# A change to a kernel

A Trainium2 kernel in raw Bass. Each change is traced through the code before it is run; then its result is given, and at the end why.

## The inputs

From the reference program:

~~~python
kernel_name = 'mk_flamingo_gated_d2_seqx_r8_9a874c'
~~~

The reference program's inputs, by name, type and shape:

~~~text
x: float32 [16, 64, 256]
ctx_512: float32 [16, 64, 64]
g_xattn: float32 [2]
g_ffn: float32 [2]
L0_ffn_wq_gate: int32 [704, 256]
L0_ffn_s_gate: float32 [704]
L0_ffn_wq_up: int32 [704, 256]
L0_ffn_s_up: float32 [704]
L0_ffn_wq_down: int32 [256, 704]
L0_ffn_s_down: float32 [256]
L1_xattn_Wc: float32 [256, 256]
L1_xattn_bc: float32 [256]
L1_ffn_gate_w: float32 [32, 256]
L1_ffn_w_gate_proj: float32 [32, 96, 256]
L1_ffn_w_up_proj: float32 [32, 96, 256]
L1_ffn_w_down_proj: float32 [32, 256, 96]
~~~

## The kernel

This version passes the check below. Parts that the changes do not touch are left out, as marked.

~~~python
from contextlib import ExitStack
import concourse.bass as bass
from concourse import mybir
ALU = mybir.AluOpType
ACT = mybir.ActivationFunctionType
AX = mybir.AxisListType
F32 = mybir.dt.float32
F32R = mybir.dt.float32r
I32 = mybir.dt.int32
P = 128
DM = 256
KC = DM // P
TT = 8
TOK = TT * P
HT = TT // 2
BATCH = 16
SEQ = 64
KEYS = 64
G = 4
# ... lines 20 to 39 left out
QT = TT // QP
# ... lines 41 to 50 left out
BACK = ((2, 3, 2, 3), (2, 3, 6, 0))
TWO = 12
X_TWO = 2
ALONE = 15
BESIDE = {0: (((0, 15),), ((0, 16),)), 1: (((0, 17),), ()), 2: (((0, 18),), ((0, 19),)), 3: (((0, 20),), ()),
          4: (((0, 21),), ()), 5: (((0, 22),), ()),
          6: (((0, 23),), ((0, 24),)), 7: (((0, 25),), ()), 8: (((0, 26),), ((0, 27),)), 9: (((0, 28),), ()),
          10: (((0, 29),), ()), 11: (((0, 30),), ()),
# ... lines 59 to 70 stand in the diff
    return next(p for p, (a, b) in enumerate(PASS) if a <= s < b)
def first(s):
    return s == PASS[pass_of(s)][0]
def last(s):
    return s + 1 == PASS[pass_of(s)][1]
def tokens(p):
    return slice(p * QTOK, (p + 1) * QTOK) if p < QP else slice((p - QP) * BLK, (p - QP + 1) * BLK)
def tiles(p):
# ... lines 79 to 87 left out
        self.eng, self.sem, self.n = eng, sem, 0
# ... lines 89 to 92 left out
    def wait(self, value=None):
# ... lines 94 to 97 left out
class Attention:
    def __init__(self, layer, kv_heads, vbd, sb, sem):
        self.layer, self.hk = layer, kv_heads
        self.d = DM // G // kv_heads
        self.ns = kv_heads * KEYS
        self.npair = kv_heads // 2
        self.units = 4 if layer == 0 else 2
        self.total = self.units * TT
        self.scale = float(self.d) ** -0.5
        self.vbd = vbd
        n = f"a{layer}_"
        self.kmask = sb(n + "kmask", [P, kv_heads])
# ... lines 110 to 116 stand in the diff
        self.q_split = sem(n + "q_split")
        self.q_transposed = sem(n + "q_transposed")
        self.q_ready = sem(n + "q_ready")
        self.scored = sem(n + "scored")
        self.sub_done = sem(n + "sub_done")
        self.p_ready = sem(n + "p_ready")
        self.pt_done = sem(n + "pt_done")
        self.pts_ready = sem(n + "pts_ready")
        self.av_done = sem(n + "av_done")
        self.y_done = sem(n + "y_done")
        self.x_done = sem(n + "x_done")
        self.xb_ready = sem(n + "xb_ready")
        self.yt_done = sem(n + "yt_done")
# ... lines 130 to 135 stand in the diff
        self.xh_ready = sem(n + "xh_ready")
        self.xl_ready = sem(n + "xl_ready")
        self.chain = sem(n + "chain")
    def tile(self, n):
        return n // self.units
    def values_of(self, pair, b):
        at = (pair * BATCH + b) * VW
        return self.vbd[:, at:at + VW]
    def diagonal(self, half, start, step, n):
        size = BATCH * VW
# ... lines 146 to 172 left out
class Feed:
    def __init__(self, sem):
# ... lines 175 to 186 left out
        self.h_split = sem(n + "h_split")
# ... lines 188 to 206 left out
def build(nc, x_in, ctx_t, ctx_in, g_xattn, g_ffn, w0, s_gate, s_up, s_down, wc_t, bc, gate_t, w1, ident_in,
          kmask0, kmask1, sel_in, out):
    with ExitStack() as stack:
        def sb(name, shape, dt=F32):
            return stack.enter_context(nc.sbuf_tensor(name, shape, dt))
        def sem(name):
            return stack.enter_context(nc.semaphore(name))
        kbd = sb("kbd", [P, RING, 2, 2, 512], F32R)
        vbd0 = sb("vbd0", [P, 4 * BATCH * VW + VPAD])
        vbd1 = sb("vbd1", [P, 2 * BATCH * VW + VPAD])
        A = [Attention(0, 8, vbd0, sb, sem), Attention(1, 4, vbd1, sb, sem)]
        F = Feed(sem)
# ... lines 219 to 221 left out
        ctx_k = sb("ctx_k", [P, BATCH, KEYS])
        kh = sb("kh", [P, BATCH, KEYS], F32R)
        kl = sb("kl", [P, BATCH, KEYS])
        ctx_v = sb("ctx_v", [P, BATCH, 64])
        tg = sb("tg", [P, 4])
        sg = sb("sg", [P, F0])
        su = sb("su", [P, F0])
        sgh = sb("sgh", [P, F0])
        suh = sb("suh", [P, F0])
        sd = sb("sd", [P, KC])
        sdt = sb("sdt", [P, KC])
        wc = sb("wc", [P, KC, DM])
        bcb = sb("bcb", [P, DM])
        gw = sb("gw", [P, KC, EXPERTS])
        gwh = sb("gwh", [P, KC, EXPERTS], F32R)
        gwl = sb("gwl", [P, KC, EXPERTS], F32R)
        neghalf = sb("neghalf", [P, TT])
        one = sb("one", [P, 1])
        stats = sb("stats", [P, TT, 6])
# ... lines 241 to 251 stand in the diff
        qt = sb("qt", [P, 2, 2, G, SEQ], F32R)
        mx = sb("mx", [P, 2, 8])
        dt_ = sb("dt_", [P, 2, 512])
        pt = sb("pt", [P, 2, 512])
        pts = sb("pts", [P, 2, 4, P])
        rc = sb("rc", [P, 2, 16])
        yt = sb("yt", [P, 2, DM])
        yts = sb("yts", [P, KC, P])
        xh = sb("xh", [P, KC, TOK], F32R)
        xl = sb("xl", [P, KC, TOK], F32R)
        wraw = sb("wraw", [P, WRAW, WPACK])
        wrawi = wraw[:].bitcast(I32)
        wf = sb("wf", [P, 2, WPACK])
        wh = sb("wh", [P, SLOTS, WPACK], F32R)
        wl = sb("wl", [P, SLOTS, WPACK], F32R)
        s_t = sb("s_t", [P, 2, BLK])
        t_t = sb("t_t", [P, 2, BLK])
        h_t = sb("h_t", [P, 2, BLK])
# ... lines 270 to 276 stand in the diff
        top = sb("top", [P, HT, TOPK])
        esum = sb("esum", [P, HT])
        sel_raw = ot[0:2 * EXPERTS].rearrange("p k n -> p (k n)")
        sel = sb("sel", [2 * EXPERTS, QUADS * P], F32R)
        wts = sb("wts", [2 * EXPERTS, 2, BLK], F32R)
        bank = [stack.enter_context(nc.psum_tensor(f"bank{i}", [P, 512], F32)) for i in range(8)]
        x_loaded = [sem("x_loaded0"), sem("x_loaded1")]
        k_loaded = [sem("k_loaded0"), sem("k_loaded1")]
        m_loaded = sem("m_loaded")
        v_loaded = sem("v_loaded")
        i_loaded = sem("i_loaded")
        g_loaded = sem("g_loaded")
        w_const = sem("w_const")
        neg_ready = sem("neg_ready")
        tanh_ready = sem("tanh_ready")
        kh_ready = sem("kh_ready")
        kl_ready = sem("kl_ready")
        v_zeroed = [sem("v_zeroed0"), sem("v_zeroed1")]
# ... lines 295 to 300 stand in the diff
            b = slice(2 * t, 2 * t + 2)
            shape = [P, 2, a.hk, KEYS]
            part = kh[:].bitcast(F32) if r == 0 else kl[:]
            slot = (a.layer * TT + t) % RING
            return ops.tensor_tensor(kbd[:, slot, r, :, 0:a.ns].rearrange("p b (h t) -> p b h t", t=KEYS),
                                     part[:, b, :].unsqueeze(2).to_broadcast(shape),
                                     a.kmask[:].unsqueeze(1).unsqueeze(3).to_broadcast(shape), ALU.mult
                                     ).then_inc(ready, 1)
# ... lines 309 to 313 left out
        def _(sp):
# ... lines 315 to 318 left out
            for half in range(2):
                sp.dma_start(ctx_k[64 * half:64 * half + 64, 0:4], kt[:, 0:4]).then_inc(k_loaded[0], 16)
            sp.dma_start(A[0].kmask[:], kmask0).then_inc(m_loaded, 16)
            sp.dma_start(ident[:], ident_in).then_inc(i_loaded, 16)
            for half in range(2):
                sp.dma_start(ctx_k[64 * half:64 * half + 64, 4:BATCH], kt[:, 4:BATCH]).then_inc(k_loaded[1], 16)
            sp.dma_start(x[:, 2:TT, :], x_v[:, 2:TT, :]).then_inc(x_loaded[1], 16)
            for dst, src in ((tg[:, 0:2], g_xattn), (tg[:, 2:4], g_ffn)):
# ... lines 327 to 337 left out
            for dst, src in ((sg[:], s_gate), (su[:], s_up), (sd[:], s_down),
                             (wc[:], wc_t.rearrange("(k p) n -> p k n", p=P)),
                             (bcb[:], bc.rearrange("(a n) -> a n", a=1).to_broadcast([P, DM])),
                             (gw[:], gate_t.rearrange("(k p) n -> p k n", p=P)), (A[1].kmask[:], kmask1)):
                sp.dma_start(dst, src).then_inc(w_const, 16)
            sp.dma_start(sel_raw, sel_in).then_inc(R.sel_loaded, 16)
            def store(t0, t1):
                for t in range(t0, t1):
# ... lines 346 to 348 left out
                if i == LOADS - MC + 12:
                    store(0, HT)
                load(i)
            store(HT, TT)
            sp.wait_ge(stored, 16 * TT)
        @block.gpsimd
        def _(pool):
            ops = nc.gpsimd
# ... lines 357 to 366 stand in the diff
                if t:
                    pool.wait_ge(a.q_transposed, t)
                elif a.layer == 1:
                    pool.wait_ge(A[0].q_transposed, TT)
                ops.tensor_tensor(qs[:, :, 0, :], src, one[:].unsqueeze(2).to_broadcast([P, G, 64]), ALU.mult
                                  ).then_inc(a.qh_ready, 1)
                pool.wait_ge(a.qh_ready, t + 1)
                ops.tensor_tensor(qs[:, :, 1, :], src, qs[:, :, 0, :].bitcast(F32), ALU.subtract
                                  ).then_inc(a.q_split, 1)
            def key_part(a, t, r):
                if a.layer == 1 and t == 0 and r == 0:
                    pool.wait_ge(w_const, 16 * 7)
# ... lines 379 to 381 left out
                elif old >= 0:
                    pool.wait_ge(A[0].scored, A[0].units * (old + 1))
                keys(ops, a, t, r, a.k_ready)
            def w_low(i):
# ... lines 386 to 388 left out
                ops.tensor_tensor(wl[:, slot, :], src, wh[:, slot, :].bitcast(F32), ALU.subtract
                                  ).then_inc(F.w_split, 1)
            def tick0(n):
                a, (t, u) = A[0], divmod(n, 4)
                if u == 0 and t + 2 < TT:
                    key_part(a, t + 2, 0)
                if n == 3:
                    pool.wait_ge(kh_ready, 2)
                    ops.tensor_tensor(kl[:, 8:BATCH], ctx_k[:, 8:BATCH], kh[:, 8:BATCH].bitcast(F32), ALU.subtract
# ... lines 398 to 402 left out
                    key_part(a, t + 2, 1)
                if u == 2 and 0 <= t - 1 < TT:
                    pool.wait_ge(a.y_done, 2 * t)
                    ops.tensor_tensor(x[:, t - 1, :], x[:, t - 1, :], yt[:, (t - 1) % 2, :], ALU.add).then_inc(a.x_done, 1)
                if u == 3 and 0 <= t - 1 < TT:
                    power2(a, t - 1)
                if u == 3 and t + 2 < TT:
                    q_split(a, t + 2)
# ... lines 411 to 422 stand in the diff
                    b = t0 + t - 2
                    if b >= 2:
                        pool.wait_ge(a.x_done, b - 1)
                    ops.tensor_tensor(xb[:, b % 2, :], x[:, b, :], bcb[:], ALU.add).then_inc(a.xb_ready, 1)
                if u == 1 and t < HT and t0 + t + 2 < TT:
                    for r in range(2):
                        key_part(a, t0 + t + 2, r)
            def tick(k, n):
                tick0(n) if k == 0 else tick1(k - 1, n)
            half = 4 * BATCH * VW // 2
            ops.memset(vbd0[:, half:], 0.0).then_inc(v_zeroed[0], 1)
            ops.memset(one[:], 1.0).then_inc(neg_ready, 1)
            ops.memset(neghalf[:], -0.5).then_inc(neg_ready, 1)
            pool.wait_ge(kh_ready, 1)
            ops.tensor_tensor(kl[:, 0:4], ctx_k[:, 0:4], kh[:, 0:4].bitcast(F32), ALU.subtract).then_inc(kl_ready, 1)
            pool.wait_ge(neg_ready, 2)
            power(A[0], 0, 2)
            q_split(A[0], 0)
            q_split(A[0], 1)
# ... lines 442 to 447 left out
            pool.wait_ge(kh_ready, 2)
            ops.tensor_tensor(kl[:, 4:8], ctx_k[:, 4:8], kh[:, 4:8].bitcast(F32), ALU.subtract).then_inc(kl_ready, 1)
            pool.wait_ge(kl_ready, 2)
            for n in range(ALONE + 1):
                tick0(n)
            for s in range(STEPS):
                if s in START:
                    tick1(START[s], 0)
                for k, n in beside(s, 0):
# ... lines 457 to 462 stand in the diff
                if s == 6:
                    ops.memset(vbd1[:], 0.0).then_inc(v_zeroed[1], 1)
                    pool.wait_ge(v_zeroed[1], 1)
                    value_ones(pool, ops, A[1])
                if s + 2 in START:
                    pool.wait_ge(bcb_ready, 1)
                    t = START[s + 2] * HT
                    power(A[1], t, t + 2)
                    q_split(A[1], t)
                if s + 1 in START:
                    t = START[s + 1] * HT
                    power(A[1], t + 2, t + 4)
                    q_split(A[1], t + 1)
        @block.scalar
        def _(act):
            def copy(dst, src, scale=1.0):
                return nc.scalar.activation(dst, src, ACT.Copy, scale=scale)
            def values(a):
                act.wait_ge(v_zeroed[a.layer], 2 - a.layer)
                for e in range(2):
                    half = slice(64 * e, 64 * e + 64)
                    copy(a.diagonal(half, e * a.d, 2 * a.d, a.d),
                         ctx_v[half].rearrange("p b (j r) -> p j b r", r=2 * a.d)[:, :, :, e * a.d:(e + 1) * a.d],
                         tg[half, 0:1] if a.layer == 0 else 1.0).then_inc(a.v_ready, 1)
            def q_copy(a, t):
                act.wait_ge(a.q_transposed, t + 1)
                if t >= 2:
                    act.wait_ge(a.scored, a.units * (t - 1))
                elif a.layer == 1:
# ... lines 492 to 497 stand in the diff
                    act.wait_ge(a.pt_done, n - 1)
                elif a.layer == 1:
                    act.wait_ge(A[0].pt_done, A[0].total)
                nc.scalar.activation(pt[:, n % 2, :], dt_[:, n % 2, :], ACT.Exp, scale=a.scale).then_inc(a.p_ready, 1)
            def pt_copy(a, n):
                act.wait_ge(a.pt_done, n + 1)
                if n >= 2:
                    act.wait_ge(a.av_done, n - 1)
                elif a.layer == 1:
                    act.wait_ge(A[0].av_done, A[0].total)
                for j in (0, 2):
                    copy(pts[:, n % 2, j:j + 2, :], bank[a.p_bank(n)][:, j * P:(j + 2) * P].rearrange(
                        "p (j c) -> p j c", c=P)).then_inc(a.pts_ready, 1)
            def yt_copy(t):
                a = A[1]
                act.wait_ge(a.yt_done, t + 1)
                if t:
                    act.wait_ge(a.proj_done, t)
                copy(yts[:], bank[a.m_bank(t)][:, 0:DM].rearrange("p (k c) -> p k c", c=P)).then_inc(a.yts_ready, 1)
            def x_high(a, t):
                act.wait_ge(a.xt_done, t + 1)
                if a.layer == 1:
                    act.wait_ge(F.u_done, PASS[t // QT][1])
                copy(xh[:, :, t * P:(t + 1) * P], bank[a.x_bank(t)][:, 0:DM].rearrange("p (k c) -> p k c", c=P)
                     ).then_inc(a.xh_ready, 1)
            def w_float(i):
# ... lines 524 to 526 left out
                nc.scalar.activation(wf[:, i % 2, :], wrawi[:, i % WRAW, :], ACT.Copy, bias=-ZERO_POINT
                                     ).then_inc(F.wf_ready, 1)
            def w_high(i):
# ... lines 530 to 536 left out
                copy(wh[:, slot, :], src).then_inc(F.wh_ready, 1)
            def tick0(n):
                a, (t, u) = A[0], divmod(n, 4)
                if u == 3 and t + 1 < TT:
                    q_copy(a, t + 1)
                if u == 2 and 0 <= t - 2 < TT:
                    x_high(a, t - 2)
                if 0 <= n - 1 < a.total:
                    pt_copy(a, n - 1)
                if n < a.total:
                    exp(a, n)
                if 2 <= n < 2 + 3 * F0 and (n - 2) % 3 == 0:
# ... lines 549 to 554 stand in the diff
                if n == 27:
                    values(A[1])
            def tick1(h, i):
# ... lines 558 to 571 stand in the diff
                c, w = s % F0, width(s)
                act.wait_ge(F.g_done, s + 1)
                if s >= 2:
                    act.wait_ge(F.sg_done, s - 1)
                nc.scalar.activation(s_t[:, s % 2, 0:w], bank[GB][:, 0:w], ACT.Tanh,
                                     scale=sgh[:, c:c + 1] if s < MOE0 else 0.5).then_inc(F.s_ready, 1)
            def round_h(s):
                w = width(s)
                if s < MOE0:
                    act.wait_ge(F.m_done, s + 1)
                else:
                    act.wait_ge(F.h_full, s - MOE0 + 1)
                if s >= 2:
                    act.wait_ge(F.dn_done, s - 1)
                copy(hh[:, s % 2, 0:w], h_t[:, s % 2, 0:w]).then_inc(F.hh_ready, 1)
            def take_out(p):
                act.wait_ge(F.dn_done, PASS[p][1])
                if p:
# ... lines 590 to 595 stand in the diff
                else:
                    copy(ot[:, 0, :], bank[DB[p][0]][:], tg[:, 3:4]).then_inc(F.ot_act, 1)
            def route_exp(h):
                act.wait_ge(R.d_ready, h + 1)
                nc.scalar.activation(ew[:], ew[:], ACT.Exp).then_inc(R.e_ready, 1)
            def route_high(h):
                act.wait_ge(R.wt_done, h + 1)
# ... lines 603 to 610 stand in the diff
            tick0(0)
# ... lines 612 to 620 stand in the diff
                    route_exp(ROUTED.index(s - 1))
                if s in START:
                    tick1(START[s], 0)
                for k, n in beside(s, 0):
                    tick(k, n + 1)
                m = s - MOE0 + PREP
                if 0 <= m < 2 * MC:
                    w_high(F0 + m)
                round_h(s)
                if s and first(s):
                    take_out(pass_of(s) - 1)
                for k, n in beside(s, 1):
# ... lines 633 to 639 stand in the diff
        def _(dve):
            ops = nc.vector
            chains = [Chain(dve, a.chain) for a in A]
            routing = Chain(dve, R.chain)
            def ln_stats(a, t0, t1):
                c = chains[a.layer]
                for t in range(t0, t1):
                    done = c.mark(ops.bn_stats(stats[:, t, :], x[:, t, :]))
                c.wait(done)
# ... lines 649 to 665 stand in the diff
                return chains[a.layer].mark(ops.reduce_max(mx[:, n % 2, :], s, AX.X))
            def shift(a, n, done):
                chains[a.layer].wait(done)
                if n >= 2:
                    dve.wait_ge(a.p_ready, n - 1)
                elif a.layer == 1:
                    dve.wait_ge(A[0].p_ready, A[0].total)
                ops.tensor_tensor(dt_[:, n % 2, :].rearrange("p (h t) -> p h t", t=KEYS),
                                  bank[a.s_bank(n)][:].rearrange("p (h t) -> p h t", t=KEYS),
                                  mx[:, n % 2, :].unsqueeze(2).to_broadcast([P, 8, KEYS]), ALU.subtract
                                  ).then_inc(a.sub_done, 1)
            def normalise(a, t, b2):
# ... lines 678 to 684 left out
                elif b2 == 0 and a.layer == 1:
                    dve.wait_ge(A[0].x_done, TT - 1 + t)
                for g2 in range(2):
                    pi, po = slice(64 * g2, 64 * g2 + 64), slice(64 * b2, 64 * b2 + 64)
                    done = ops.tensor_tensor(
                        yt[po, t % 2].rearrange("p (h i g d) -> p i h g d", h=a.hk, i=2, g=2)[:, :, :, g2, :],
                        o[pi, :, 0:64].rearrange("p i (h d) -> p i h d", d=a.d),
                        rs[pi].unsqueeze(3).to_broadcast([64, 2, a.hk, a.d]), ALU.mult)
                done.then_inc(a.y_done, 1)
            def residual(t):
                a = A[1]
                dve.wait_ge(a.xb_ready, t + 1)
                dve.wait_ge(a.proj_done, t + 1)
                ops.scalar_tensor_tensor(x[:, t, :], bank[a.m_bank(t)][:, 0:DM], tg[:, 1:2], xb[:, t % 2, :],
                                         ALU.mult, ALU.add).then_inc(a.x_done, 1)
            def next_stats(a, t):
                c = chains[a.layer]
# ... lines 702 to 716 stand in the diff
                ops.tensor_tensor(xl[:, :, tok], bank[a.x_bank(t)][:, 0:DM].rearrange("p (k c) -> p k c", c=P),
                                  xh[:, :, tok].bitcast(F32), ALU.subtract).then_inc(a.xl_ready, 1)
            def tick0(n):
                a, (t, u) = A[0], divmod(n, 4)
                if n < a.total:
                    done = maximum(a, n)
                if n < TWO:
# ... lines 724 to 731 stand in the diff
                    ln_stats(a, t + 2, t + 3)
                if u == 2 and 0 <= t - 1 < TT:
                    normalise(a, t - 1, 1)
                if u == 2 and 0 <= t - 2 < TT:
# ... lines 736 to 747 stand in the diff
                    ops.tensor_tensor(gwl[:], gw[:], gwh[:].bitcast(F32), ALU.subtract).then_inc(R.gw_split, 1)
            def tick1(h, i):
# ... lines 750 to 780 stand in the diff
                ops.scalar_tensor_tensor(t_t[:, k, 0:w], s_t[:, k, 0:w], 1.0, bank[GB][:, 0:w], ALU.add, ALU.mult
                                         ).then_inc(F.sg_done, 1)
            def multiply(s):
                k, w = s % 2, width(s)
                dve.wait_ge(F.u_done, s + 1)
# ... lines 786 to 791 stand in the diff
                    ops.tensor_tensor(t_t[:, k, :], bank[UB][:], t_t[:, k, :], ALU.mult).then_inc(F.m_done, 1)
            def weigh(s):
                k = s % 2
                dve.wait_ge(F.m_done, s + 1)
                dve.wait_ge(R.spread_done, (pass_of(s) - QP) * QUADS + quad(s) + 1)
                ops.tensor_tensor(h_t[:, k, :], bank[MASK][:], t_t[:, k, :], ALU.mult).then_inc(F.h_full, 1)
            def split_h(s):
                k, w = s % 2, width(s)
                dve.wait_ge(F.hh_ready, s + 1)
                ops.tensor_tensor(hl[:, k, 0:w], h_t[:, k, 0:w], hh[:, k, 0:w].bitcast(F32), ALU.subtract
                                  ).then_inc(F.h_split, 1)
            def take_out(p):
                dve.wait_ge(F.dn_done, PASS[p][1])
                dve.wait_ge(F.back_done, backs(p))
                ops.tensor_scalar(ot[:, 1, :], bank[DB[p][1]][:], tg[:, 3:4], None, ALU.mult).then_inc(F.ot_dve, 1)
            def add_quarter(p):
                t0, t1 = p * QT, (p + 1) * QT
                dve.wait_ge(F.back_done, t1)
                ops.tensor_tensor(x[:, t0:t1, :], bank[DB[p][0]][:].rearrange("p (t d) -> p t d", d=DM),
                                  x[:, t0:t1, :], ALU.add).then_inc(F.x_done, QT)
# ... lines 812 to 815 left out
            def route(h):
# ... lines 817 to 824 left out
                ops.tensor_tensor(ew[:], lg[:], top[:, :, 0:1].to_broadcast([P, HT, EXPERTS]), ALU.subtract
# ... lines 826 to 830 left out
            def route_norm(h):
                dve.wait_ge(R.e_ready, h + 1)
                routing.link(ops.tensor_tensor(ew[:], ew[:], rep[:], ALU.mult))
                routing.link(ops.reduce_sum(esum[:], ew[:], AX.X))
                routing.link(ops.reciprocal(esum[:], esum[:]))
                ops.scalar_tensor_tensor(ew[:], ew[:], 0.5, esum[:].unsqueeze(2).to_broadcast([P, HT, EXPERTS]),
                                         ALU.mult, ALU.mult).then_inc(R.w_ready, 1)
            def route_low(h):
                dve.wait_ge(R.wt_hi, h + 1)
                ops.tensor_tensor(wts[EXPERTS:2 * EXPERTS, h, :], bank[PB][0:EXPERTS, :],
                                  wts[0:EXPERTS, h, :].bitcast(F32), ALU.subtract).then_inc(R.wt_lo, 1)
            ops.memset(vbd0[:, 0:4 * BATCH * VW // 2], 0.0).then_inc(v_zeroed[0], 1)
            dve.wait_ge(x_loaded[0], 16)
            ln_stats(A[0], 0, 2)
# ... lines 845 to 854 stand in the diff
                if s:
                    split_h(s - 1)
                if s - 2 in ROUTED:
                    route_low(ROUTED.index(s - 2))
                if s in START:
                    tick1(START[s], 0)
                for k, n in beside(s, 0):
                    tick(k, n + 1)
# ... lines 863 to 868 left out
                if s - 1 in ROUTED:
                    route_norm(ROUTED.index(s - 1))
                for k, n in beside(s, 1):
                    tick(k, n + 1)
                if s == PASS[QP + 1][0]:
                    take_out(QP)
                if 0 <= s - PASS[QP + 1][0] - 1 < HT:
                    add_tile(QP, s - PASS[QP + 1][0] - 1)
# ... lines 877 to 886 stand in the diff
            take_out(QP + 1)
            for t in range(HT):
                add_tile(QP + 1, t)
        @block.tensor
        def _(pe):
            def q_transposes(a, t):
                pe.wait_ge(a.q_split, t + 1)
                if t:
# ... lines 895 to 901 left out
                for g in range(G):
# ... lines 903 to 905 left out
            def scores(a, n):
# ... lines 907 to 915 left out
                elif a.layer == 1:
# ... lines 917 to 925 left out
            def p_transposes(a, n):
# ... lines 927 to 929 left out
                elif a.layer == 1:
                    pe.wait_ge(A[0].pts_ready, 2 * A[0].total)
                if a.layer == 1 and n >= 2 * HT:
                    t, u = divmod(n, 2)
# ... lines 934 to 937 left out
                    if u == 1 and t - 2 >= HT:
                        pe.wait_ge(a.yts_ready, t - 1)
# ... lines 940 to 943 left out
            def values(a, n):
# ... lines 945 to 952 left out
                elif n == 0 and a.layer == 1:
# ... lines 954 to 961 left out
            def y_transposes(t):
                a = A[1]
                pe.wait_ge(a.y_done, 2 * (t + 1))
                if t % HT:
                    pe.wait_ge(a.x_done, t)
                pe.wait_ge(a.q_ready, (t // HT + 1) * HT)
                if t >= HT:
                    pe.wait_ge(a.pts_ready, 2 * min(2 * t + 5, a.total))
                for k in range(KC):
                    done = nc.tensor.transpose(bank[a.m_bank(t)][:, k * P:(k + 1) * P], yt[:, t % 2, k * P:(k + 1) * P],
                                               ident[:])
                done.then_inc(a.yt_done, 1)
            def project(t):
                a = A[1]
                pe.wait_ge(a.yts_ready, t + 1)
                if t >= HT:
                    pe.wait_ge(a.pts_ready, 2 * min(2 * t + 6, a.total))
                for k in range(KC):
                    done = nc.tensor.matmul(bank[a.m_bank(t)][:, 0:DM], yts[:, k, :], wc[:, k, :], start=(k == 0),
                                            stop=(k == KC - 1))
                done.then_inc(a.proj_done, 1)
            def x_transposes(a, t):
                pe.wait_ge(a.xm_ready, t + 1)
                if t:
                    pe.wait_ge(a.xl_ready, t)
                if a.layer == 0 and t >= X_TWO:
                    pe.wait_ge(a.q_ready, min(t + 3, TT))
                if a.layer == 1 and t == 0:
                    pe.wait_ge(A[0].xl_ready, TT)
                if a.layer == 1 and t >= HT:
                    pe.wait_ge(a.sub_done, a.total)
                for k in range(KC):
                    done = nc.tensor.transpose(bank[a.x_bank(t)][:, k * P:(k + 1) * P], xm[:, k * P:(k + 1) * P],
                                               ident[:])
                done.then_inc(a.xt_done, 1)
            def logits(t):
# ... lines 998 to 1004 stand in the diff
                if t == 0:
                    pe.wait_ge(R.gw_split, 2)
                col = 3 * P + t % HT * EXPERTS
                tok = slice(t * P, (t + 1) * P)
                for k in range(KC):
                    for i, (xs, ws) in enumerate(((xh, gwh), (xh, gwl), (xl, gwh))):
                        done = nc.tensor.matmul(bank[a.m_bank(t)][:, col:col + EXPERTS], xs[:, k, tok], ws[:, k, :],
                                                start=(k == 0 and i == 0), stop=(k == KC - 1 and i == 2))
                if t % HT == HT - 1:
                    done.then_inc(R.logits_done, 1)
            def tick0(n):
                a, (t, u) = A[0], divmod(n, 4)
                if u == 2 and t + 1 < TT:
                    q_transposes(a, t + 1)
                if u == 1 and 0 <= t - 2 < TT:
                    x_transposes(a, t - 2)
                if n + 1 < a.total:
                    scores(a, n + 1)
                if 0 <= n - 2 < a.total:
                    values(a, n - 2)
                if n < a.total:
                    p_transposes(a, n)
            def tick1(h, i):
# ... lines 1028 to 1049 stand in the diff
                nc.tensor.matmul(o, wh[:, slot, w_sl], rh, start=first, stop=False, skip_group_check=reopened)
                nc.tensor.matmul(o, wh[:, slot, w_sl], rl, start=False, stop=False, skip_group_check=reopened)
                return nc.tensor.matmul(o, wl[:, slot, w_sl], rh, start=False, stop=stop, skip_group_check=reopened)
            def slot_of(s):
                return (s % F0 if s < MOE0 else s - MOE0) % SLOTS
            def gate(s):
                p = pass_of(s)
                if s < F0:
                    pe.wait_ge(F.w_split, s + 1)
                elif s >= MOE0:
# ... lines 1060 to 1081 left out
            def down(s):
                p, k, w = pass_of(s), s % 2, width(s)
                pe.wait_ge(F.h_split, s + 1)
# ... lines 1085 to 1134 left out
            for s in range(STEPS):
                gate(s)
                if s in START:
                    scores(A[1], START[s] * 2 * HT)
# ... lines 1139 to 1149 left out
                if s + 1 in START:
                    q_transposes(A[1], START[s + 1] * HT)
# ... lines 1152 to 1156 left out
def kernel(x, ctx_512, g_xattn, g_ffn, L0_ffn_wq_gate, L0_ffn_s_gate, L0_ffn_wq_up, L0_ffn_s_up, L0_ffn_wq_down,
# ... lines 1158 to 1163 left out
    A = np.asarray
# ... lines 1165 to 1180 left out
    ins = {
        "x_in": A(x).reshape(TOK, DM),
        "ctx_t": ctx.transpose(2, 0, 1).reshape(64, BATCH * KEYS),
# ... lines 1184 to 1208 left out
    return r.results[0]["out"].reshape(BATCH, SEQ, DM)
~~~

## The check

Each version is built for the chip and then run in the instruction-level simulator with its race detector on. The run must end, and the outputs must be finite and agree with the reference within bounds. A version can fail by a data race, a semaphore race, a deadlock, NaN or inf, wrong values, a read of memory that it has not written, or a refusal by the build. The simulator fills memory that was never written with NaN and refuses most reads of bytes that still belong to an earlier tile.

## Change 1, to the kernel above

~~~diff
--- before.py
+++ after.py
@@ -59,12 +59,17 @@
           12: (((0, 31),), ((0, 32),)), 13: (((0, 33),), ((0, 34),)), 14: (((1, 0),), ((0, 35),)),
           15: (((1, 1),), ((1, 2), (0, 36))), 16: (((1, 3),), ((1, 4), (0, 37))),
           17: (((1, 5),), ((1, 6), (0, 38))), 18: (((1, 7),), ((1, 8),)), 19: (((1, 9),), ((1, 10),)),
-          20: (((1, 11),), ((1, 12),)), 21: (((1, 13),), ((1, 14),)), 22: (((1, 15),), ((1, 16),))}
+          20: (((1, 11),), ()), 21: (((1, 12),), ()), 22: (((1, 13),), ((1, 14),))}
 BESIDE.update({s: ((), ((2, s - 28),)) for s in range(28, 45)})
 START = {14: 0, 27: 1}
 ROUTED = (22, 44)
 BACK_AT = {7: 0, 13: 1, 19: 2, 25: 3}
 PREP = 3
+LAG = {"y": (4, 5), "project": (5, 6), "residual": (6, 7), "apply": (7, 8), "turn": (7, 9), "split": (8, 10),
+       "logits": (8, 10)}
+def due(stage, h, i):
+    t, odd = divmod(i - LAG[stage][h], 2)
+    return [] if odd or not 0 <= t < HT else [h * HT + t]
 def beside(s, place):
     return BESIDE[s][place] if s in BESIDE else ()
 def pass_of(s):
@@ -110,7 +115,10 @@
         self.k_ready = sem(n + "k_ready")
         self.v_ready = sem(n + "v_ready")
         self.ones_ready = sem(n + "ones_ready")
+        self.mean_ready = sem(n + "mean_ready")
+        self.mean2_ready = sem(n + "mean2_ready")
         self.var_ready = sem(n + "var_ready")
+        self.pow_ready = sem(n + "pow_ready")
         self.rstd_ready = sem(n + "rstd_ready")
         self.xn_ready = sem(n + "xn_ready")
         self.qh_ready = sem(n + "qh_ready")
@@ -130,6 +138,7 @@
         self.yts_ready = sem(n + "yts_ready")
         self.proj_done = sem(n + "proj_done")
         self.var2_ready = sem(n + "var2_ready")
+        self.pow2_ready = sem(n + "pow2_ready")
         self.rstd2_ready = sem(n + "rstd2_ready")
         self.xm_ready = sem(n + "xm_ready")
         self.xt_done = sem(n + "xt_done")
@@ -241,11 +250,15 @@
         mv = sb("mv", [P, TT, 2])
         ve = sb("ve", [P, TT])
         rstd = sb("rstd", [P, TT])
+        nmean = sb("nmean", [P, TT])
+        nmr = sb("nmr", [P, TT])
         xn = sb("xn", [P, DM])
         stats2 = sb("stats2", [P, 6])
         mv2 = sb("mv2", [P, 2])
         ve2 = sb("ve2", [P, 1])
         rstd2 = sb("rstd2", [P, 1])
+        nmean2 = sb("nmean2", [P, 1])
+        nmr2 = sb("nmr2", [P, 1])
         xm = sb("xm", [P, DM])
         xb = sb("xb", [P, 2, DM])
         qs = sb("qs", [P, G, 2, 64], F32R)
@@ -270,7 +283,6 @@
         hh = sb("hh", [P, 2, BLK], F32R)
         hl = sb("hl", [P, 2, BLK], F32R)
         ot = sb("ot", [P, KC, BLK])
-        idle = sb("idle", [P, 1])
         lg = sb("lg", [P, HT, EXPERTS])
         rep = sb("rep", [P, HT, EXPERTS])
         ew = sb("ew", [P, HT, EXPERTS])
@@ -295,6 +307,8 @@
         k0_ready = sem("k0_ready")
         bcb_ready = sem("bcb_ready")
         scales_ready = sem("scales_ready")
+        suh_ready = sem("suh_ready")
+        sdt_ready = sem("sdt_ready")
         stored = sem("stored")
         block = stack.enter_context(nc.Block())
         def keys(ops, a, t, r, ready):
@@ -357,10 +371,21 @@
             def power(a, t0, t1):
                 pool.wait_ge(a.var_ready, t1)
                 ops.tensor_tensor(rstd[:, t0:t1], ve[:, t0:t1], neghalf[:, 0:t1 - t0], ALU.pow
+                                  ).then_inc(a.pow_ready, t1 - t0)
+                pool.wait_ge(a.pow_ready, t1)
+                pool.wait_ge(a.mean_ready, t1)
+                ops.tensor_tensor(nmr[:, t0:t1], nmean[:, t0:t1], rstd[:, t0:t1], ALU.mult
                                   ).then_inc(a.rstd_ready, t1 - t0)
             def power2(a, t):
                 pool.wait_ge(a.var2_ready, t + 1)
-                ops.tensor_tensor(rstd2[:], ve2[:], neghalf[:, 0:1], ALU.pow).then_inc(a.rstd2_ready, 1)
+                if t:
+                    pool.wait_ge(a.xm_ready, t)
+                elif a.layer == 1:
+                    pool.wait_ge(A[0].xm_ready, TT)
+                ops.tensor_tensor(rstd2[:], ve2[:], neghalf[:, 0:1], ALU.pow).then_inc(a.pow2_ready, 1)
+                pool.wait_ge(a.pow2_ready, t + 1)
+                pool.wait_ge(a.mean2_ready, t + 1)
+                ops.tensor_tensor(nmr2[:], nmean2[:], rstd2[:], ALU.mult).then_inc(a.rstd2_ready, 1)
             def q_split(a, t):
                 src = xn[:].rearrange("p (g d) -> p g d", g=G)
                 pool.wait_ge(a.xn_ready, t + 1)
@@ -411,12 +436,15 @@
                 if t == TT - 1 and u in (1, 3):
                     for r in range(2):
                         key_part(A[1], u // 2, r)
+                if n == 12:
+                    pool.wait_ge(scales_ready, 1)
+                    ops.tensor_tensor(suh[:], sgh[:], su[:], ALU.mult).then_inc(suh_ready, 1)
                 if n >= 4 and (n - 4) % 3 == 0 and (n - 4) // 3 < F0:
                     w_low((n - 4) // 3)
             def tick1(h, i):
                 a, (t, u), t0 = A[1], divmod(i, 2), h * HT
-                if u == 1 and 0 <= t - 3 < HT:
-                    power2(a, t0 + t - 3)
+                for b in due("residual", h, i):
+                    power2(a, b)
                 if u == 0 and t + 2 < HT:
                     q_split(a, t0 + t + 2)
                 if u == 0 and 0 <= t - 2 < HT:
@@ -457,6 +485,7 @@
                     tick(k, n + 1)
                 m = s - MOE0 + PREP - 1
                 if 0 <= m < 2 * MC:
+                    pool.wait_ge(F.h_split, s)
                     w_low(F0 + m)
                 for k, n in beside(s, 1):
                     tick(k, n + 1)
@@ -492,6 +521,29 @@
                     act.wait_ge(A[0].scored, A[0].total)
                 copy(qt[:, t % 2], bank[a.m_bank(t)][:].rearrange("p (g b s) -> p b g s", b=2, s=SEQ)
                      ).then_inc(a.q_ready, 1)
+            def layer_norm(a, t):
+                act.wait_ge(a.rstd_ready, t + 1)
+                if t:
+                    act.wait_ge(a.q_split, t)
+                elif a.layer == 1:
+                    act.wait_ge(A[0].q_split, TT)
+                nc.scalar.activation(xn[:].rearrange("p (g h d) -> p h g d", g=G, d=a.d),
+                                     x[:, t, :].rearrange("p (h g d) -> p h g d", g=G, d=a.d), ACT.Identity,
+                                     bias=nmr[:, t:t + 1], scale=rstd[:, t:t + 1]).then_inc(a.xn_ready, 1)
+            def next_apply(a, t):
+                act.wait_ge(a.rstd2_ready, t + 1)
+                if t:
+                    act.wait_ge(a.xt_done, t)
+                elif a.layer == 1:
+                    act.wait_ge(A[0].xt_done, TT)
+                nc.scalar.activation(xm[:], x[:, t, :], ACT.Identity, bias=nmr2[:], scale=rstd2[:]
+                                     ).then_inc(a.xm_ready, 1)
+            def scales():
+                act.wait_ge(w_const, 16 * 7)
+                act.wait_ge(tanh_ready, 1)
+                copy(sgh[:], sg[:], 0.5).then_inc(scales_ready, 1)
+                copy(sdt[:], sd[:], tg[:, 2:3]).then_inc(sdt_ready, 1)
+                copy(bcb[:], bcb[:], tg[:, 1:2]).then_inc(bcb_ready, 1)
             def exp(a, n):
                 act.wait_ge(a.sub_done, n + 1)
                 if n >= 2:
@@ -549,6 +601,12 @@
                     w_float((n - 2) // 3)
                 if 3 <= n < 3 + 3 * F0 and (n - 3) % 3 == 0:
                     w_high((n - 3) // 3)
+                if u == 0 and 0 <= t - 2 < TT:
+                    next_apply(a, t - 2)
+                if u == 3 and t + 2 < TT:
+                    layer_norm(a, t + 2)
+                if n == 10:
+                    scales()
                 if n == 12:
                     act.wait_ge(R.sel_loaded, 16)
                     copy(sel[:], sel_raw).then_inc(R.sel_ready, 1)
@@ -558,14 +616,18 @@
                 a, (t, u), t0, n = A[1], divmod(i, 2), h * HT, h * HT * 2 + i
                 if u == 1 and t + 1 < HT:
                     q_copy(a, t0 + t + 1)
-                if u == 0 and 0 <= t - 3 < HT:
-                    yt_copy(t0 + t - 3)
-                if u == 0 and 0 <= t - 5 < HT:
-                    x_high(a, t0 + t - 5)
+                for b in due("project", h, i):
+                    yt_copy(b)
+                for b in due("split", h, i):
+                    x_high(a, b)
                 if 0 <= i - 1 < 2 * HT:
                     pt_copy(a, n - 1)
                 if i < 2 * HT:
                     exp(a, n)
+                for b in due("apply", h, i):
+                    next_apply(a, b)
+                if u == 0 and t + 2 < HT:
+                    layer_norm(a, t0 + t + 2)
             def tick(k, n):
                 tick0(n) if k == 0 else tick1(k - 1, n)
             def gate(s):
@@ -590,6 +652,7 @@
                     act.wait_ge(F.back_done, backs(p))
                 if p < QP:
                     act.wait_ge(R.sel_ready, 1)
+                    act.wait_ge(sdt_ready, 1)
                     for h in range(KC):
                         copy(ot[:, h, 0:QTOK], bank[DB[p][h]][:, h * QTOK:(h + 1) * QTOK], sdt[:, h:h + 1]
                              ).then_inc(F.ot_act, 1)
@@ -603,8 +666,8 @@
                 copy(wts[0:EXPERTS, h, :], bank[PB][0:EXPERTS, :]).then_inc(R.wt_hi, 1)
             act.wait_ge(k_loaded[0], 32)
             copy(kh[:, 0:4], ctx_k[:, 0:4]).then_inc(kh_ready, 1)
-            act.wait_ge(k_loaded[1], 32)
-            copy(kh[:, 4:BATCH], ctx_k[:, 4:BATCH]).then_inc(kh_ready, 1)
+            layer_norm(A[0], 0)
+            layer_norm(A[0], 1)
             q_copy(A[0], 0)
             act.wait_ge(g_loaded, 32)
             nc.scalar.activation(tg[:], tg[:], ACT.Tanh).then_inc(tanh_ready, 1)
@@ -612,9 +675,11 @@
             act.wait_ge(tanh_ready, 1)
             act.wait_ge(v_loaded, 32)
             values(A[0])
+            act.wait_ge(k_loaded[1], 32)
+            copy(kh[:, 4:BATCH], ctx_k[:, 4:BATCH]).then_inc(kh_ready, 1)
             for n in range(1, ALONE + 1):
                 tick0(n)
-            act.wait_ge(scales_ready, 4)
+            act.wait_ge(scales_ready, 1)
             for s in range(STEPS):
                 gate(s)
                 if s - 1 in ROUTED:
@@ -633,7 +698,10 @@
                     tick(k, n + 1)
                 if s - 1 in ROUTED:
                     route_high(ROUTED.index(s - 1))
+                if s + 2 in START:
+                    layer_norm(A[1], START[s + 2] * HT)
                 if s + 1 in START:
+                    layer_norm(A[1], START[s + 1] * HT + 1)
                     q_copy(A[1], START[s + 1] * HT)
             take_out(2 + QP - 1)
         @block.vector
@@ -649,17 +717,10 @@
                 for t in range(t0, t1):
                     done = c.mark(ops.bn_aggr(mv[:, t, :], stats[:, t, :]))
                 c.wait(done)
+                ops.tensor_scalar(nmean[:, t0:t1].unsqueeze(2), mv[:, t0:t1, 0:1], -1.0, None, ALU.mult
+                                  ).then_inc(a.mean_ready, t1 - t0)
                 ops.tensor_scalar(ve[:, t0:t1].unsqueeze(2), mv[:, t0:t1, 1:2], EPS, None, ALU.add
                                   ).then_inc(a.var_ready, t1 - t0)
-            def layer_norm(a, t):
-                dve.wait_ge(a.rstd_ready, t + 1)
-                if t:
-                    dve.wait_ge(a.q_split, t)
-                elif a.layer == 1:
-                    dve.wait_ge(A[0].q_split, TT)
-                ops.tensor_scalar(xn[:].rearrange("p (g h d) -> p h g d", g=G, d=a.d),
-                                  x[:, t, :].rearrange("p (h g d) -> p h g d", g=G, d=a.d),
-                                  mv[:, t, 0:1], rstd[:, t:t + 1], ALU.subtract, ALU.mult).then_inc(a.xn_ready, 1)
             def maximum(a, n):
                 dve.wait_ge(a.scored, n + 1)
                 s = bank[a.s_bank(n)][:].rearrange("p (h t) -> p h t", t=KEYS)
@@ -702,15 +763,12 @@
                 dve.wait_ge(a.x_done, t + 1)
                 c.link(ops.bn_stats(stats2[:], x[:, t, :]))
                 c.link(ops.bn_aggr(mv2[:], stats2[:]))
+                if t:
+                    dve.wait_ge(a.rstd2_ready, t)
+                elif a.layer == 1:
+                    dve.wait_ge(A[0].rstd2_ready, TT)
+                ops.tensor_scalar(nmean2[:], mv2[:, 0:1], -1.0, None, ALU.mult).then_inc(a.mean2_ready, 1)
                 ops.tensor_scalar(ve2[:], mv2[:, 1:2], EPS, None, ALU.add).then_inc(a.var2_ready, 1)
-            def next_apply(a, t):
-                dve.wait_ge(a.rstd2_ready, t + 1)
-                if t:
-                    dve.wait_ge(a.xt_done, t)
-                elif a.layer == 1:
-                    dve.wait_ge(A[0].xt_done, TT)
-                ops.tensor_scalar(xm[:], x[:, t, :], mv2[:, 0:1], rstd2[:], ALU.subtract, ALU.mult
-                                  ).then_inc(a.xm_ready, 1)
             def x_low(a, t):
                 dve.wait_ge(a.xh_ready, t + 1)
                 tok = slice(t * P, (t + 1) * P)
@@ -724,8 +782,6 @@
                     shift(a, n, done)
                 if u == 0 and 0 <= t - 1 < TT:
                     normalise(a, t - 1, 0)
-                if u == 0 and 0 <= t - 2 < TT:
-                    next_apply(a, t - 2)
                 if u == 1 and t + 2 < TT:
                     if t == 0:
                         dve.wait_ge(x_loaded[1], 16)
@@ -736,12 +792,8 @@
                     x_low(a, t - 2)
                 if u == 3 and 0 <= t - 1 < TT:
                     next_stats(a, t - 1)
-                if u == 3 and t + 2 < TT:
-                    layer_norm(a, t + 2)
                 if TWO <= n < a.total:
                     shift(a, n, done)
-                if n == 10:
-                    scales()
                 if n == 26:
                     ops.tensor_copy(gwh[:], gw[:]).then_inc(R.gw_split, 1)
                     dve.wait_ge(R.gw_split, 1)
@@ -750,31 +802,18 @@
                 a, (t, u), t0, n = A[1], divmod(i, 2), h * HT, h * HT * 2 + i
                 if i < 2 * HT:
                     done = maximum(a, n)
-                if u == 1 and 0 <= t - 3 < HT:
-                    residual(t0 + t - 3)
+                for b in due("residual", h, i):
+                    residual(b)
                 if 0 <= i - 3 < 2 * HT:
                     normalise(a, (n - 3) // 2, (n - 3) % 2)
-                if u == 1 and 0 <= t - 3 < HT:
-                    next_stats(a, t0 + t - 3)
-                if u == 0 and 0 <= t - 4 < HT:
-                    next_apply(a, t0 + t - 4)
-                if u == 0 and 0 <= t - 5 < HT:
-                    x_low(a, t0 + t - 5)
+                for b in due("residual", h, i):
+                    next_stats(a, b)
+                for b in due("split", h, i):
+                    x_low(a, b)
                 if i < 2 * HT:
                     shift(a, n, done)
-                if u == 0 and t + 2 < HT:
-                    layer_norm(a, t0 + t + 2)
             def tick(k, n):
                 tick0(n) if k == 0 else tick1(k - 1, n)
-            def scales():
-                dve.wait_ge(w_const, 16 * 7)
-                dve.wait_ge(tanh_ready, 1)
-                ops.tensor_scalar(sgh[:], sg[:], 0.5, None, ALU.mult).then_inc(scales_ready, 1)
-                ops.scalar_tensor_tensor(suh[:], sg[:], 0.5, su[:], ALU.mult, ALU.mult).then_inc(scales_ready, 1)
-                ops.tensor_scalar(sdt[:], sd[:], tg[:, 2:3], None, ALU.mult).then_inc(scales_ready, 1)
-                ops.tensor_scalar(bcb[:], bcb[:], tg[:, 1:2], None, ALU.mult).then_inc(bcb_ready, 1)
-                dve.wait_ge(scales_ready, 3)
-                ops.tensor_copy(idle[:], one[:]).then_inc(scales_ready, 1)
             def gate(s):
                 k, w = s % 2, width(s)
                 dve.wait_ge(F.s_ready, s + 1)
@@ -786,6 +825,7 @@
                 dve.wait_ge(F.sg_done, s + 1)
                 if s < MOE0:
                     c = s % F0
+                    dve.wait_ge(suh_ready, 1)
                     ops.scalar_tensor_tensor(h_t[:, k, 0:w], bank[UB][:, 0:w], suh[:, c:c + 1], t_t[:, k, 0:w],
                                              ALU.mult, ALU.mult).then_inc(F.m_done, 1)
                 else:
@@ -845,10 +885,8 @@
             dve.wait_ge(m_loaded, 16)
             dve.wait_ge(kh_ready, 1)
             keys(ops, A[0], 0, 0, k0_ready)
-            layer_norm(A[0], 0)
             dve.wait_ge(kl_ready, 1)
             keys(ops, A[0], 0, 1, k0_ready)
-            layer_norm(A[0], 1)
             for n in range(ALONE + 1):
                 tick0(n)
             for s in range(STEPS):
@@ -877,10 +915,6 @@
                 if s in BACK_AT:
                     dve.wait_ge(F.x_done, backs(BACK_AT[s] + 1))
                     ln_stats(A[1], backs(BACK_AT[s]), backs(BACK_AT[s] + 1))
-                if s + 2 in START:
-                    layer_norm(A[1], START[s + 2] * HT)
-                if s + 1 in START:
-                    layer_norm(A[1], START[s + 1] * HT + 1)
                 if s in ROUTED:
                     route(ROUTED.index(s))
             split_h(STEPS - 1)
@@ -998,7 +1032,7 @@
                 a = A[1]
                 pe.wait_ge(a.xl_ready, t + 1)
                 end = (t // HT + 1) * HT
-                pe.wait_ge(a.yts_ready, min(t + 3, end))
+                pe.wait_ge(a.yts_ready, min(t + 2 + t // HT, end))
                 pe.wait_ge(a.x_done, min(t + 2, end))
                 if t >= HT:
                     pe.wait_ge(a.pts_ready, 2 * a.total)
@@ -1028,22 +1062,24 @@
                 a, (t, u), t0, n = A[1], divmod(i, 2), h * HT, h * HT * 2 + i
                 if u == 0 and t + 1 < HT:
                     q_transposes(a, t0 + t + 1)
-                if u == 0 and 0 <= t - 5 < HT:
-                    logits(t0 + t - 5)
-                if u == 0 and 0 <= t - 3 < HT:
-                    project(t0 + t - 3)
-                if h == 1 and u == 1 and 0 <= t - 2 < HT:
-                    y_transposes(t0 + t - 2)
-                if u == 1 and 0 <= t - 4 < HT:
-                    x_transposes(a, t0 + t - 4)
+                for b in due("logits", h, i):
+                    logits(b)
+                for b in due("project", h, i):
+                    project(b)
+                if h == 1:
+                    for b in due("y", h, i):
+                        y_transposes(b)
+                for b in due("turn", h, i):
+                    x_transposes(a, b)
                 if i + 1 < 2 * HT:
                     scores(a, n + 1)
                 if 0 <= i - 2 < 2 * HT:
                     values(a, n - 2)
                 if i < 2 * HT:
                     p_transposes(a, n)
-                if h == 0 and u == 1 and 0 <= t - 2 < HT:
-                    y_transposes(t0 + t - 2)
+                if h == 0:
+                    for b in due("y", h, i):
+                        y_transposes(b)
             def tick(k, n):
                 tick0(n) if k == 0 else tick1(k - 1, n)
             def product(o, w_sl, slot, rh, rl, first, stop, reopened=False):
~~~

### Trace

1. Hunks in order.
 - `BESIDE` steps 20 to 22 shrink; `LAG` and `due` set the layer-1 stage ticks.
 - New semaphores `mean_ready`, `mean2_ready`, `pow_ready`, `pow2_ready`.
 - New small SBUF tensors `nmean`, `nmr`, `nmean2`, `nmr2`; `idle` goes. New `suh_ready`, `sdt_ready`.
 - Pool: `power`, `power2` add a multiply; `suh` is computed at n == 12; `power2` is called through `due`; `w_low` is preceded by a wait on `h_split`.
 - ACT: gains `layer_norm`, `next_apply`, `scales`; the second `kh` copy moves later; `take_out` waits `sdt_ready`.
 - DVE: loses those three, gains `nmean` and `nmean2`, waits `suh_ready`.
 - PE: `logits` wait on `yts_ready` changes; stages go through `due`.

2. Tick coverage. Pool, ACT and DVE run `tick(k, n + 1)`. PE needs only `scores` at START, so its stream is one tick earlier per slot; its call lines are left out. For h=0 the last entry is (1,14): others reach i=15, PE i=14. The longest lag is 8 + 2*3 = 14, so `logits(3)` runs at step 22, where `route(0)` waits. For h=1, entries 0..16 cover `logits` at 10 + 6 = 16 and `split` at 16. Every tile gets each stage once.

3. h=1 against the old formulas: y 5, project 6, residual 7, apply 8, turn 9, split 10 equal the old ones. Only h=0 moves earlier.

4. h=0, b=0. PE i=4 `y_transposes(0)` waits `y_done` 2; DVE `normalise` at i=3 and 4 gives it. It also waits `q_ready` 4, and `q_copy(3)` is on ACT at i=5. Could this be a cycle? ACT i=5 begins with `q_copy(3)`, needing `q_transposed` 4 from the head of PE i=4 and `scored` 4. ACT i=4 ends at `exp(4)`, needing `sub_done` 5 and so `scored` 5 from PE i=3. After it comes `yt_copy(0)`, waiting `yt_done` 1. `q_copy` is before `yt_copy`, so no ring in the ticks.

5. Between those ticks ACT passes `round_h(16)`, which needs `m_done` 17 and so `up(16)` on PE. The lines ordering PE's up phase and second place are left out. ACT and DVE both put place 1 after the up product is consumed; a matching PE order closes this, but it stays unverified.

6. Following tiles. `project(0)` at PE i=5 waits `yts_ready` 1 (ACT i=5). `residual(0)` at DVE i=6 waits `proj_done` 1 and `xb_ready` 1 (pool i=4). `y_transposes(1)` at PE i=6 waits `x_done` 1, from DVE i=6 before `normalise`. Pool i=6 `power2(0)` gets var2 from DVE i=6; ACT i=7 applies; PE i=7 turns; ACT and DVE i=8 split; PE i=8 `logits(0)`. The last tile, b=3, runs 10, 11, 12, 13, 13, 14, 14.

7. `logits` shares m_bank. At h=0 tick 8+2t, transposes issued earlier reach b = t+1, so `yts_ready` t+2 is right. Projects reach t+1, so `x_done` t+2 is right. At h=1 the y transposes reach t+2, and `t + 2 + t // HT` gives t+3. The Trainium skill calls two engines in one bank and quadrant a collision; these waits keep PE away from the readers.

8. `x_transposes` at h=0 now begins at i=7, before `p_transposes(7)`. Its waits are `xm_ready`, `xl_ready` t and, at t=0, `A[0].xl_ready` 8 (DVE n=38, step 16; PE i=7 is step 18). `x_bank` is left out, so its overlap with attention banks cannot be checked. The waits tie it to layer 0's x bank, and the s-bank wait exists only for t >= HT.

9. `power`: pow increments `pow_ready`, pool waits t1, then multiplies. Counts 2, 3, ..8 in layer 0 and 2, 4, 6, 8 in layer 1 match. `nmean` precedes `ve` and follows `c.wait(done)`; `mean_ready` is waited.

10. `rstd2`, `nmr2` against ACT's earlier read: `pool.wait_ge(a.xm_ready, t)` or `A[0].xm_ready, TT` closes it. `nmean2` and `ve2` against pool's read: DVE waits `rstd2_ready` t. `mv2` is read only on DVE now. Ring? Layer-0 `power2(t-1)` at u==3 needs `xm_ready` t-1, from ACT at u==0 of the same `t`. That apply needs the previous tile's `power2`. No ring.

11. `xn`: ACT waits `q_split` t. `xm`: ACT waits `xt_done` t. ACT's reads of `x` follow `rstd_ready`, hence DVE's load and residual waits. Pool's later write of `x` follows `y_done`, which descends from that read through q and scores. For `next_apply`, the later add follows `back_done`, after gates that use xh.

12. Startup. ACT does kh[0:4], `layer_norm(0)`, then `layer_norm(1)` waiting `q_split` 1. Pool gets `var_ready` 2 from DVE, powers, then `q_split(0)`. `q_split(1)` needs `q_transposed` 1 from PE. Then `q_copy(0)` and `tick0(0)` with `exp(0)`: DVE's first keys use kh[0:4] and kl[0:4]. The late `kh_ready` 2 is awaited by pool for kl[4:8], and nothing ACT does before that copy needs it in the printed lines. Lines 442-447 are unseen.

13. Among the removed DVE waits: `w_const` 112 and `tanh_ready`. DVE reads `gw` at n == 26 with no own wait. ACT waits `w_const` 112 at n=10 before `exp(11)`; DVE `shift` at n=13 waits `p_ready` 12, so the order is carried. `tg` in `residual` and `take_out` is covered likewise, since ACT waits `tanh_ready` before later work.

14. `scales`: `sgh` increments `scales_ready` to 1; pool waits it at n == 12 and writes `suh` = 0.5·sg·su, the old value. DVE waits `suh_ready`; ACT waits `sdt_ready`. `bcb` in place increments `bcb_ready`, awaited by pool before layer 1. The count of 4 is gone from both sides.

15. Legality and values. ACTIVATE computes func(scale·x + bias), per-partition operands allowed, as the Trainium skill's ScalarE page states; x·rstd - mean·rstd equals the old result up to rounding. Everything is fp32 in SBUF, and the four-dimensional view resembles that in `values`. Space grows by a few small columns.

16. Pool's `F.h_split` >= s: `split_h(s - 1)` runs early in DVE step s and needs ACT's `round_h(s-1)` only. At s=22 no future pool work is needed. `layer_norm(A[1], 0)` at step 12 waits `rstd_ready` 1, from pool in the same step, with variance from step 7.

17. Weighing: no printed line fails. The riskiest new access is `x_transposes` two ticks earlier, guarded by `xl_ready` and `A[0].xl_ready, TT`, with `x_bank` unseen. Second is the `q_ready` wait of step 4, closed by `q_copy` standing before `yt_copy`. The forecast is a pass, with doubt left by the unseen PE order.

Verdict before the run: it passes the check (chance of passing: 79 in 100).

### Result

The version passed the check.

## Why change 1 passed

A near version failed with a data race:

~~~text
RaceCondition: Single-core race (core 0)
WRITE(rstd2) without proper synchronization with prior op READ(rstd2) which is Activation instruction #238, but this WRITE is only synchronized with Activation instructions through #237.
Prior Instruction I-1276 : ACT Activation wait:S[a1_xt_done]>=2 out=[dt.float32@xm_set:[[256, 128], [1, 256]]] in=[dt.float32@x_set+512:[[2048, 128], [1, 256]], dt.float32@nmr2_set:[[1, 128], [1, 1]], dt.float32@rstd2_set:[[1, 128], [1, 1]], 0] func=ActivationFunctionType.Identity  update:S[a1_xm_ready]++1
[cut]
~~~

From that version to this one:

~~~diff
--- before.py
+++ after.py
@@ -379,4 +379,8 @@
             def power2(a, t):
                 pool.wait_ge(a.var2_ready, t + 1)
+                if t:
+                    pool.wait_ge(a.xm_ready, t)
+                elif a.layer == 1:
+                    pool.wait_ge(A[0].xm_ready, TT)
                 ops.tensor_tensor(rstd2[:], ve2[:], neghalf[:, 0:1], ALU.pow).then_inc(a.pow2_ready, 1)
                 pool.wait_ge(a.pow2_ready, t + 1)
@@ -760,4 +764,8 @@
                 c.link(ops.bn_stats(stats2[:], x[:, t, :]))
                 c.link(ops.bn_aggr(mv2[:], stats2[:]))
+                if t:
+                    dve.wait_ge(a.rstd2_ready, t)
+                elif a.layer == 1:
+                    dve.wait_ge(A[0].rstd2_ready, TT)
                 ops.tensor_scalar(nmean2[:], mv2[:, 0:1], -1.0, None, ALU.mult).then_inc(a.mean2_ready, 1)
                 ops.tensor_scalar(ve2[:], mv2[:, 1:2], EPS, None, ALU.add).then_inc(a.var2_ready, 1)
~~~

The easiest place to break was the one-column scratch `rstd2`, written by Pool and now read by ACT. While DVE did the apply, DVE's own order put that read before the next `var2_ready`, which Pool awaits. With ACT reading, `var2_ready` no longer covers it. In this version `pool.wait_ge(a.xm_ready, t)` does, with `A[0].xm_ready, TT` at the layer change.

The near version lacks these lines. Its message names the ACT Identity with `a1_xt_done` >= 2 and `x_set+512`, so `next_apply(A[1], 2)`. The unordered write is likely the `pow` of `power2(A[1], 3)`. In ACT's tick i=11, `yt_copy(3)` comes just before `next_apply(2)`. `project(3)` waits `yts_ready` 4, `residual(3)` waits `proj_done` 4, and `var2_ready` 4 follows. That chain covers ACT likely through #237, the `yt_copy`, and misses #238. With `xm_ready` >= 3 the write waits for #238 itself.

The second pair of waits, on `rstd2_ready`, keeps DVE from overwriting `nmean2` and `ve2` before Pool has read them; leaving out that pair alone was not run. The deciding rule is from the message: a write must be ordered behind the read itself, not the instruction before it.

On a chip. No chip run of this version is shown, and a pass in the simulator leaves that open.

The trace in hindsight. The forecast was right. Step 10 decided it: it quotes `pool.wait_ge(a.xm_ready, t)` as closing `rstd2` and `nmr2`, adds DVE's `rstd2_ready` wait for `nmean2` and `ve2`, and rules out a ring. None of them is false. Step 17 ranks the earlier `x_transposes` as the riskiest access, while the near run failed on `rstd2`. Steps 2, 5, 8 and 12 rested partly on left-out lines (PE's step order, `x_bank`, Pool's start), and so did the layer-0 counts of step 9. The pass settles, for the simulator, the doubt about PE's order in step 5 and the bank overlap in step 8.

To carry over. When the reader of a small reused buffer moves to another engine, check that the next write is ordered behind that reading instruction itself, not only behind an earlier instruction of its engine. A chain that returns through an earlier instruction of the same engine leaves the read open.
